# Startup constants reworked: embedding row sums and the bias-row broadcast moved to the tensor engine, input DMAs split over two queues, and the warm-up products rearranged

A Trainium2 kernel in raw Bass, reviewed for correctness before it was run.

## The reference

~~~python
import numpy as np
import jax
import jax.numpy as jnp
def _softmax(x, axis=-1):
    return jax.nn.softmax(x, axis=axis)
def _gelu(x):
    return jax.nn.gelu(x, approximate=True)
def _silu(x):
    return jax.nn.silu(x)
def _sigmoid(x):
    return jax.nn.sigmoid(x)
def _layernorm(x, axis=-1, eps=1e-05):
    m = jnp.mean(x, axis=axis, keepdims=True)
    v = jnp.var(x, axis=axis, keepdims=True)
    return (x - m) / jnp.sqrt(v + eps)
def _scatter_add(tgt, idx, src, axis=0):
    return tgt.at[idx].add(src)
def _segment_sum(src, seg, n):
    return jax.ops.segment_sum(src, seg, n)
kernel_name = 'mk_lm_tower_d1_tok_ids2048_r4_246ce0'
def setup_inputs(seed: int=0):
    np.random.seed(seed)
    _w = jnp.asarray
    def _rec_inputs():
        import jax
        import jax.numpy as jnp
        _rk = jax.random.key(seed)
        x = jax.random.randint(jax.random.fold_in(_rk, 1), (1, 2048), 0, 128, jnp.int32)
        return x
    x = _rec_inputs()
    def _L0_tok_setup():
        import jax, jax.numpy as jnp
        import numpy as np
        VOCAB = 128
        D_VIS = 512
        D_TXT = 512
        EPS = 1e-06
        VOCAB_OFFSET = 0
        def rms_norm(x, weight, eps):
            xf = x.astype(jnp.float32)
            var = jnp.mean(xf * xf, axis=-1, keepdims=True)
            normed = xf * jax.lax.rsqrt(var + eps)
            if weight is not None:
                normed = normed * weight.astype(jnp.float32)
            return normed.astype(x.dtype)
        key = jax.random.key(seed)
        k_ids, k_emb, k_w, k_proj = jax.random.split(key, 4)
        input_ids = jax.random.randint(k_ids, (8, 1024), 0, VOCAB, dtype=jnp.int64)
        emb_table = jax.random.normal(k_emb, (VOCAB, D_VIS), dtype=jnp.float32) * 0.02
        norm_weight = jnp.ones((D_VIS,), dtype=jnp.float32) + 0.01 * jax.random.normal(k_w, (D_VIS,), dtype=jnp.float32)
        proj_weight = jax.random.normal(k_proj, (D_TXT, D_VIS), dtype=jnp.float32) * 0.02
        return {'input_ids': input_ids, 'emb_table': emb_table, 'norm_weight': norm_weight, 'proj_weight': proj_weight}
    _L0_tok_all = _L0_tok_setup()
    _L0_tok_in = {k: v for k, v in _L0_tok_all.items() if k in ('emb_table', 'norm_weight', 'proj_weight')}
    del _L0_tok_all
    def _L0_attn_setup():
        import jax, jax.numpy as jnp
        import numpy as np
        B, S, H = (4, 512, 512)
        key = jax.random.key(seed)
        k1, k2, k3 = jax.random.split(key, 3)
        xav_qkv = float(np.sqrt(6.0 / (H + 3 * H)))
        xav_out = float(np.sqrt(6.0 / (H + H)))
        return {'hidden_states': jax.random.normal(k1, (B, S, H), dtype=jnp.float32), 'w_qkv': jax.random.uniform(k2, (3 * H, H), minval=-xav_qkv, maxval=xav_qkv, dtype=jnp.float32), 'b_qkv': jnp.zeros((3 * H,), dtype=jnp.float32), 'w_out': jax.random.uniform(k3, (H, H), minval=-xav_out, maxval=xav_out, dtype=jnp.float32), 'b_out': jnp.zeros((H,), dtype=jnp.float32)}
    _L0_attn_all = _L0_attn_setup()
    _L0_attn_in = {k: v for k, v in _L0_attn_all.items() if k in ('w_qkv', 'b_qkv', 'w_out', 'b_out')}
    del _L0_attn_all
    def _L0_ffn_setup():
        import jax, jax.numpy as jnp
        import numpy as np
        NUM_EXPERTS = 8
        TOP_K = 2
        HIDDEN = 512
        INTER = 704
        BSZ, SEQ = (4, 512)
        key = jax.random.key(seed)
        ks = jax.random.split(key, 6)
        s = 0.02
        return {'hidden_states': jax.random.normal(ks[0], (BSZ, SEQ, HIDDEN), jnp.float32), 'gate_w': jax.random.normal(ks[1], (NUM_EXPERTS, HIDDEN), jnp.float32) * s, 'gate_b': jnp.zeros((NUM_EXPERTS,), jnp.float32), 'expert_bias': jax.random.normal(ks[2], (NUM_EXPERTS,), jnp.float32) * 0.01, 'w_gate_up': jax.random.normal(ks[3], (NUM_EXPERTS, 2 * INTER, HIDDEN), jnp.float32) * s, 'w_down': jax.random.normal(ks[4], (NUM_EXPERTS, HIDDEN, INTER), jnp.float32) * s}
    _L0_ffn_all = _L0_ffn_setup()
    _L0_ffn_in = {k: v for k, v in _L0_ffn_all.items() if k in ('gate_w', 'gate_b', 'expert_bias', 'w_gate_up', 'w_down')}
    del _L0_ffn_all
    return {'x': x, 'L0_tok_emb_table': _L0_tok_in['emb_table'], 'L0_tok_norm_weight': _L0_tok_in['norm_weight'], 'L0_tok_proj_weight': _L0_tok_in['proj_weight'], 'L0_attn_w_qkv': _L0_attn_in['w_qkv'], 'L0_attn_b_qkv': _L0_attn_in['b_qkv'], 'L0_attn_w_out': _L0_attn_in['w_out'], 'L0_attn_b_out': _L0_attn_in['b_out'], 'L0_ffn_gate_w': _L0_ffn_in['gate_w'], 'L0_ffn_gate_b': _L0_ffn_in['gate_b'], 'L0_ffn_expert_bias': _L0_ffn_in['expert_bias'], 'L0_ffn_w_gate_up': _L0_ffn_in['w_gate_up'], 'L0_ffn_w_down': _L0_ffn_in['w_down']}
def reference(x, L0_tok_emb_table, L0_tok_norm_weight, L0_tok_proj_weight, L0_attn_w_qkv, L0_attn_b_qkv, L0_attn_w_out, L0_attn_b_out, L0_ffn_gate_w, L0_ffn_gate_b, L0_ffn_expert_bias, L0_ffn_w_gate_up, L0_ffn_w_down):
    import jax
    import jax.numpy as jnp
    def _L0_tok_ref(input_ids, emb_table, norm_weight, proj_weight):
        import jax, jax.numpy as jnp
        import numpy as np
        VOCAB = 128
        D_VIS = 512
        D_TXT = 512
        EPS = 1e-06
        VOCAB_OFFSET = 0
        def rms_norm(x, weight, eps):
            xf = x.astype(jnp.float32)
            var = jnp.mean(xf * xf, axis=-1, keepdims=True)
            normed = xf * jax.lax.rsqrt(var + eps)
            if weight is not None:
                normed = normed * weight.astype(jnp.float32)
            return normed.astype(x.dtype)
        hard_emb = emb_table[input_ids - VOCAB_OFFSET]
        hard_emb_norm = rms_norm(hard_emb, norm_weight, EPS)
        proj = jnp.einsum('bsd,ed->bse', hard_emb_norm, proj_weight)
        return rms_norm(proj, None, EPS)
    def _L0_attn_ref(hidden_states, w_qkv, b_qkv, w_out, b_out):
        import jax, jax.numpy as jnp
        import numpy as np
        B, S, H = (4, 512, 512)
        Bc, Sc, Hc = hidden_states.shape
        scaling = jnp.sqrt(jnp.asarray(Hc, hidden_states.dtype))
        qkv = jnp.einsum('bsh,oh->bso', hidden_states, w_qkv) + b_qkv
        q, k, v = jnp.split(qkv, 3, axis=-1)
        scores = jnp.einsum('bqh,bkh->bqk', q, k) / scaling
        probs = jax.nn.softmax(scores, axis=-1)
        context = jnp.einsum('bqk,bkh->bqh', probs, v)
        out = jnp.einsum('bsh,oh->bso', context, w_out) + b_out
        return out
    def _L0_ffn_ref(hidden_states, gate_w, gate_b, expert_bias, w_gate_up, w_down):
        import jax, jax.numpy as jnp
        import numpy as np
        NUM_EXPERTS = 8
        TOP_K = 2
        HIDDEN = 512
        INTER = 704
        BSZ, SEQ = (4, 512)
        bsz, seq_len, hidden_dim = hidden_states.shape
        x = hidden_states.reshape(-1, hidden_dim)
        T = x.shape[0]
        E = w_gate_up.shape[0]
        router_logits = x @ gate_w.T + gate_b
        routing = jax.nn.softmax(router_logits.astype(jnp.float32), axis=-1)
        routing = routing + expert_bias.astype(jnp.float32)
        topk_w, topk_idx = jax.lax.top_k(routing, TOP_K)
        topk_w = topk_w.astype(x.dtype)
        comb = jnp.zeros((T, E), x.dtype).at[jnp.arange(T)[:, None], topk_idx].add(topk_w)
        out = jnp.zeros_like(x)
        for e in range(E):
            gate_up = x @ w_gate_up[e].T
            g, u = jnp.split(gate_up, 2, axis=1)
            inter = jax.nn.silu(g) * u
            out = out + inter @ w_down[e].T * comb[:, e:e + 1]
        return out.reshape(bsz, seq_len, hidden_dim)
    h = _L0_tok_ref(x, L0_tok_emb_table, L0_tok_norm_weight, L0_tok_proj_weight)
    h = h + _L0_attn_ref(_layernorm(h, axis=-1), L0_attn_w_qkv, L0_attn_b_qkv, L0_attn_w_out, L0_attn_b_out)
    h = h + _L0_ffn_ref(_layernorm(h, axis=-1), L0_ffn_gate_w, L0_ffn_gate_b, L0_ffn_expert_bias, L0_ffn_w_gate_up, L0_ffn_w_down)
    return h
_drawn_inputs = setup_inputs
def setup_inputs(seed=0):
    import zlib
    import numpy as np
    out = dict(_drawn_inputs(seed))
    spreads = {'L0_attn_b_qkv': (0.0, 0.1), 'L0_attn_b_out': (0.0, 0.1), 'L0_ffn_gate_b': (0.0, 0.8)}
    factors = {'L0_tok_norm_weight': 5.666,
     'L0_ffn_gate_w': 4.07,
     'L0_ffn_expert_bias': 8.0,
     'L0_ffn_w_gate_up': 3.352,
     'L0_ffn_w_down': 3.355}
    for name, (base, spread) in spreads.items():
        noise = np.random.default_rng([zlib.crc32(name.encode()), seed]).standard_normal(out[name].shape)
        drawn = base * np.exp(spread * noise) if base else spread * noise
        out[name] = jnp.asarray(drawn.astype(out[name].dtype))
    for name, factor in factors.items():
        out[name] = (out[name] * factor).astype(out[name].dtype)
    return out
~~~

## The kernel before

This version passed the check below.

Parts that the change does not touch are left out, as marked.

~~~python
from contextlib import ExitStack
import concourse.bass as bass
from concourse import mybir
F32 = mybir.dt.float32
F32R = mybir.dt.float32r
I32 = mybir.dt.int32
BF16 = mybir.dt.bfloat16
ALU = mybir.AluOpType
ACT = mybir.ActivationFunctionType
AX = mybir.AxisListType
P = 128
BANK = 512
RMS_EPS = 1e-6
LN_EPS = 1e-5
ABSENT = -1e30
NO_EXPERT = -3e38
TAKEN = -1e38
WARM_UP = 6
def tower_program(nc, ids, emb, embT, cols, rows, projT, wqkvT, woT, gate_up, down, out):
    T = out.shape[0]
    D = emb.shape[1]
    DC = D // P
    TB = T // P
    EXPERTS, HALVES, _, _, _, HALF = gate_up.shape
    STEPS = EXPERTS * HALVES
    SPP = 2 * HALVES
    PAIRS = STEPS // SPP
    CHUNKS = SPP * HALF // P
    EDGE = [(s * HALF) // P for s in range(SPP + 1)]
    GROUP = [(EDGE[s], EDGE[s + 1]) for s in range(SPP)]
    GMAX = max(b - a for a, b in GROUP)
    GU = DC * 2 * HALF
    SCALE = float(D) ** -0.5
    assert emb.shape[0] == P and T % P == 0 and HALF * SPP == CHUNKS * P and D == BANK
    NW, BQKV, GW = 0, DC, DC + 3 * DC
    BO, GB, EB = 0, D, D + EXPERTS
    with ExitStack() as ctx:
        def sb(name, shape, dt=F32):
            return ctx.enter_context(nc.sbuf_tensor(name, shape, dt))
        def sem(name):
            return ctx.enter_context(nc.semaphore(name))
        raw_gu = sb("raw_gu", [P, SPP, GU])
        raw_dn = sb("raw_dn", [P, CHUNKS, D])
# ... lines 44 to 46 left out
        dn_lo = sb("dn_lo", [P, 2, GMAX, D], F32R)
        onehot = sb("onehot", [P, T], F32R)
        wk = sb("wk", [P, DC, D])
        wo = sb("wo", [P, DC, D])
        ident_b = sb("ident_b", [P, TB], BF16)
        zeros = sb("zeros", [P, 1], BF16)
        wv = raw_gu[:, 2, 0:DC * D].rearrange("p (c o) -> p c o", c=DC)
        embT_sb = raw_gu[:, 2, DC * D:DC * D + DC * P].rearrange("p (c v) -> p c v", c=DC)
        proj_sb = raw_gu[:, 3, 0:DC * D].rearrange("p (c o) -> p c o", c=DC)
        emb_sb = raw_gu[:, 3, DC * D:DC * D + D]
        late = raw_dn[:, GROUP[2][0]:, :].rearrange("p c d -> p (c d)")
        wq = late[:, 0:DC * D].rearrange("p (c o) -> p c o", c=DC)
        embT_w = late[:, DC * D:DC * D + DC * P].rearrange("p (c v) -> p c v", c=DC)
        BUF = DC * 2 * (HALF + EXPERTS)
        flat = "p a c g n -> p (a c g n)"
        wqkv_hi, wqkv_lo = (
            [gu.rearrange(flat)[:, 0:DC * D], gu.rearrange(flat)[:, BUF:BUF + DC * D],
             dn.rearrange("p a c d -> p (a c d)")[:, 0:DC * D]]
            for gu, dn in ((gu_hi[:, :, :, :, :], dn_hi[:, :, :, :]), (gu_lo[:, :, :, :, :], dn_lo[:, :, :, :])))
# ... lines 66 to 68 left out
            gu.rearrange(flat)[:, 0:GMAX * D].rearrange("p (c o) -> p c o", c=GMAX)
            for gu in (gu_hi[:, :, :, :, :], gu_lo[:, :, :, :, :]))
        last_interT_hi, last_interT_lo = (
            gu.rearrange(flat)[:, GMAX * D:GMAX * (D + P)].rearrange("p (c v) -> p c v", c=GMAX)
            for gu in (gu_hi[:, :, :, :, :], gu_lo[:, :, :, :, :]))
        out_sb = raw_gu[:, :, :].rearrange("p s n -> p (s n)")[:, 0:TB * D].rearrange("p (j d) -> p j d", j=TB)
        cols_sb = sb("cols_sb", [P, cols.shape[1]])
        gate_w = cols_sb[:, GW:GW + DC * EXPERTS].rearrange("p (c e) -> p c e", c=DC)
        rows_sb = sb("rows_sb", [P, rows.shape[1]])
        ids_sb = sb("ids_sb", [TB, P], I32)
        ids_f = sb("ids_f", [TB, 2, P])
        ids_b = sb("ids_b", [P, P], BF16)
        ident = sb("ident", [P, P])
        ident_r = sb("ident_r", [P, P], F32R)
        row_index = sb("row_index", [P, 1])
        exponent = sb("exponent", [P, 2])
        counts = sb("counts", [P, DC])
        count = sb("count", [P, 1])
        count_wide = sb("count_wide", [P, P])
        count_row = sb("count_row", [P, P])
        absent_row = sb("absent_row", [P, P])
        stat = sb("stat", [P, 64])
        h = sb("h", [P, D])
        hb = sb("hb", [P, D])
        x1 = sb("x1", [P, D])
        qkv = sb("qkv", [P, 3, D])
        x1T_hi = sb("x1T_hi", [P, DC, P], F32R)
        x1T_lo = sb("x1T_lo", [P, DC, P], F32R)
        qkvT = sb("qkvT", [P, 3, DC, P])
        vo = sb("vo", [P, D])
        score = sb("score", [P, P])
        prob = sb("prob", [P, P])
        probT = sb("probT", [P, P])
        h2 = sb("h2", [P, D])
# ... lines 103 to 120 left out
        ps_gu = ctx.enter_context(nc.psum_tensor("ps_gu", [P, 4, BANK], F32))
        ps_t = ctx.enter_context(nc.psum_tensor("ps_t", [P, 2, BANK], F32))
        ps_x = ctx.enter_context(nc.psum_tensor("ps_x", [P, BANK], F32))
        ps_acc = ctx.enter_context(nc.psum_tensor("ps_acc", [P, BANK], F32))
        vo_bank = [ps_gu[:, 3, 0:D // 2], ps_acc[:, 0:D // 2]]
        gather_bank = [ps_gu[:, 0], ps_gu[:, 1], ps_gu[:, 2], ps_gu[:, 3], ps_t[:, 0], ps_t[:, 1]]
        HW = D // 2
        half_cols = [slice(0, HW), slice(HW, D)]
        GATHERS = ([(0, 0, 1), (0, 1, 1)] + [(0, j, 2) for j in range(2, TB, 2)]
                   + [(1, j, 2) for j in range(0, TB, 2)])
        STORES = [[0], [1], [2], [3], [4, 5], [6], [7], [8], [9], [10], [11, 12], [13, 14], [15, 16]]
        assert TB == 16
        ids_in, cols_in, rows_in, emb_in, embT_in = (
            sem(n) for n in ("ids_in", "cols_in", "rows_in", "emb_in", "embT_in"))
        proj_in = [sem(f"proj_in{c}") for c in range(DC)]
        wv_in, wq_in, wk_in, wo_in = (sem(n) for n in ("wv_in", "wq_in", "wk_in", "wo_in"))
        gu_in = [sem(f"gu_in{s}") for s in range(SPP)]
        dn_in = [sem(f"dn_in{s}") for s in range(SPP)]
        zeroed, consts, zeros_ready = sem("zeroed"), sem("consts"), sem("zeros_ready")
        ids_fixed, ids_spread, onehot_ready = sem("ids_fixed"), sem("ids_spread"), sem("onehot_ready")
        counted, count_widened, count_spread, counts_ready = (
            sem(n) for n in ("counted", "count_widened", "count_spread", "counts_ready"))
        emb_squared, embT_scaled, projected = sem("emb_squared"), sem("embT_scaled"), sem("projected")
        moments, c0_ready, scale_step, scales_ready = (
            sem(n) for n in ("moments", "c0_ready", "scale_step", "scales_ready"))
        x1_ready, h_ready, hb_ready, x1_turned, x1T_hi_ready, x1T_lo_ready = (
            sem(n) for n in ("x1_ready", "h_ready", "hb_ready", "x1_turned", "x1T_hi_ready", "x1T_lo_ready"))
        wqkv_hi_done, wqkv_lo_done = sem("wqkv_hi_done"), sem("wqkv_lo_done")
        wk_last_lo_done = sem("wk_last_lo_done")
        gate_split = sem("gate_split")
        qkv_done, qkv_ready, q_turned, k_turned, v_turned, q_ready, k_ready, v_ready = (
            sem(n) for n in ("qkv_done", "qkv_ready", "q_turned", "k_turned", "v_turned",
# ... lines 153 to 196 left out
        def copy_out(eng, i, done):
            n, j, blocks = GATHERS[i]
            src = gather_bank[i % 6][:, 0:blocks * HW].rearrange("p (j d) -> p j d", j=blocks)
            eng.wait_ge(gathered, i + 1)
            if done is even_out:
                eng.activation(out_sb[:, j:j + blocks, half_cols[n]], src, ACT.Copy).then_inc(done, 1)
            else:
                eng.tensor_copy(out_sb[:, j:j + blocks, half_cols[n]], src).then_inc(done, 1)
        block = ctx.enter_context(nc.Block())
        @block.sync
        def _(sp):
            sp.dma_start(ids_sb[:], ids).then_inc(ids_in, 16)
            sp.dma_start(cols_sb[:], cols).then_inc(cols_in, 16)
            sp.dma_start(embT_sb, embT).then_inc(embT_in, 16)
            for c in range(DC):
                sp.dma_start(proj_sb[:, c], projT[:, c]).then_inc(proj_in[c], 16)
            for part, (dst, landed) in enumerate(((wv, wv_in), (wq, wq_in), (wk[:], wk_in))):
                sp.dma_start(dst, wqkvT[part]).then_inc(landed, 16)
                if part == 0:
                    sp.dma_start(emb_sb, emb).then_inc(emb_in, 16)
            sp.dma_start(wo[:], woT).then_inc(wo_in, 16)
            sp.dma_start(rows_sb[:], rows.to_broadcast([P, rows.shape[1]])).then_inc(rows_in, 16)
            def load_pair(pair):
                for s in range(SPP):
                    a, b = GROUP[s]
                    if isinstance(pair, int) and pair == 0:
                        if s == 2:
                            sp.wait_ge(wqkv_lo_done, DC)
                            sp.wait_ge(embT_scaled, 1)
                        if s == 3:
                            sp.wait_ge(projected, 1)
                            sp.wait_ge(emb_squared, 1)
                    pair_wait(sp, gu_hi_done, pair, SPP * DC, (s + 1 - SPP) * DC)
                    pair_wait(sp, gu_lo_done, pair, SPP * DC, (s + 1 - SPP) * DC)
                    sp.dma_start(raw_gu[:, s, :], gate_up_rows[pair * SPP + s]).then_inc(gu_in[s], 16)
                    if isinstance(pair, int) and pair == 0 and s >= 2:
                        sp.wait_ge(wqkv_lo_done, 2 * DC)
                        sp.wait_ge(projected, 1)
                    pair_wait(sp, dn_hi_done, pair, SPP, s + 1 - SPP)
                    pair_wait(sp, dn_lo_done, pair, SPP, s + 1 - SPP)
                    sp.dma_start(raw_dn[:, a:b, :], down[pair, :, a:b, :]).then_inc(dn_in[s], 16)
            gate_up_rows = gate_up.rearrange("e h p c g n -> (e h) p (c g n)")
            over_pairs(sp, load_pair)
            out_rows = out.rearrange("(p j) d -> p j d", j=TB)
            for loads in STORES:
                if any(i % 2 == 0 for i in loads):
                    sp.wait_ge(even_out, loads[-1] // 2 + 1)
                if any(i % 2 == 1 for i in loads):
                    sp.wait_ge(odd_out, (loads[-1] + 1) // 2)
                n, a, _ = GATHERS[loads[0]]
                b = GATHERS[loads[-1]][1] + GATHERS[loads[-1]][2]
                sp.dma_start(out_rows[:, a:b, half_cols[n]], out_sb[:, a:b, half_cols[n]]).then_inc(stored, 16)
            sp.wait_ge(stored, 16 * len(STORES))
        @block.gpsimd
        def _(pool):
            pool.memset(ident_b[:], 0.0).then_inc(zeroed, 1)
            pool.memset(ident[:], 0.0).then_inc(zeroed, 1)
            pool.wait_ge(zeroed, 2)
            for square, n in ((ident_b, TB), (ident, P)):
                pool.affine_select(out=square[:], in_=square[:], compare_op=ALU.not_equal, fill=1.0,
                                   base=0, pattern=[[-1, n]], channel_multiplier=1).then_inc(consts, 1)
            pool.iota(row_index[:], [[0, 1]], base=0, channel_multiplier=1,
                      allow_small_or_imprecise_dtypes=True).then_inc(consts, 1)
            pool.memset(exponent[:], -0.5).then_inc(consts, 1)
            pool.wait_ge(emb_squared, 1)
            pool.tensor_scalar(c0, sumsq, RMS_EPS / D, RMS_EPS * RMS_EPS, ALU.mult, ALU.add).then_inc(c0_ready, 1)
            pool.wait_ge(scale_step, 3)
            pool.wait_ge(consts, 4)
            pool.tensor_tensor(scales, u2, exponent[:], ALU.pow).then_inc(scales_ready, 1)
            pool.wait_ge(wqkv_hi_done, 3 * DC)
            pool.tensor_tensor(wqkv_lo[2][:, DC - 1], wk[:, DC - 1], wqkv_hi[2][:, DC - 1].bitcast(F32),
                               ALU.subtract).then_inc(wk_last_lo_done, 1)
            pool.wait_ge(h_ready, 1)
            pool.wait_ge(rows_in, 16)
            pool.tensor_tensor(hb[:], h[:], rows_sb[:, BO:BO + D], ALU.add).then_inc(hb_ready, 1)
            def split_pair(pair):
                if not isinstance(pair, int):
                    down_lo(pair - 1, SPP - 1)
                for s in range(SPP - 1):
                    if not (isinstance(pair, int) and pair == 0 and s == 0):
                        down_lo(pair, s)
            def down_lo(pair, s):
                a, b = GROUP[s]
# ... lines 280 to 287 left out
            pool.tensor_tensor(gu_lo[:, 0, 0, :, 0:HALF], gu_chunk(0, 0),
                               gu_hi[:, 0, 0, :, 0:HALF].bitcast(F32), ALU.subtract).then_inc(gu_lo_done, 1)
            pool.wait_ge(h2_hi_ready, 1)
            pool.tensor_tensor(h2_lo, h2[:], h2_hi.bitcast(F32), ALU.subtract).then_inc(h2_lo_ready, 1)
            pool.wait_ge(moments2, 2)
            pool.tensor_scalar(u3, mv2[:, 1:2], LN_EPS, float(D * D), ALU.add, ALU.mult).then_inc(moments2, 1)
            pool.wait_ge(moments2, 3)
            pool.tensor_tensor(k2, u3, exponent[:, 0:1], ALU.pow).then_inc(k2_ready, 1)
            pool.wait_ge(gu_hi_done, 2 * DC)
            pool.tensor_tensor(gu_lo[:, 1, DC - 1, :, 0:HALF], gu_chunk(1, DC - 1),
                               gu_hi[:, 1, DC - 1, :, 0:HALF].bitcast(F32), ALU.subtract).then_inc(pool_lo_done, 1)
            down_lo(0, 0)
            over_pairs(pool, split_pair)
        @block.scalar
        def _(act):
            def gu_hi_chunk(pair, s, c):
                buf = s % 2
                if c == 0:
                    act.wait_ge(gu_in[s], (pair + 1) * 16)
                    buffer_free(act, gu_summed, pair, s, qkv_done, s + 1)
                act.activation(gu_hi[:, buf, c, :, 0:HALF], gu_chunk(s, c), ACT.Copy).then_inc(gu_hi_done, 1)
            def down_hi(pair, s):
                a, b = GROUP[s]
                act.wait_ge(dn_in[s], (pair + 1) * 16)
                if is_last(pair, s):
                    act.wait_ge(gu_summed, STEPS - 1)
                    dst = last_dn_hi[:, 0:b - a, :]
                else:
                    buffer_free(act, down_summed, pair, s, qkv_done, 3)
                    dst = dn_hi[:, s % 2, 0:b - a, :]
                act.activation(dst, raw_dn[:, a:b, :], ACT.Copy).then_inc(dn_hi_done, 1)
            def silu_of(pair, s):
                pair_wait(act, gu_summed, pair, SPP, s + 1)
# ... lines 321 to 323 left out
            def interT_hi_of(pair, s):
# ... lines 325 to 331 left out
                act.activation(dst,
                               ps_t[:, s % 2, 0:(b - a) * P].rearrange("p (c v) -> p c v", v=P),
                               ACT.Copy).then_inc(turned_hi, 1)
            def qkv_hi(part, landed, chunks):
                act.wait_ge(landed, 16)
                for c in chunks:
                    act.activation(wqkv_hi[part][:, c], (wv, wq, wk)[part][:, c], ACT.Copy).then_inc(wqkv_hi_done, 1)
            def qkv_scaled(part):
                act.wait_ge(qkv_done, part + 1)
                act.activation(qkv[:, part], ps_gu[:, part], ACT.Copy, scale=k_x1).then_inc(qkv_ready, 1)
            act.wait_ge(consts, 2)
            act.activation(ident_r[:], ident[:], ACT.Copy).then_inc(ident_ready, 1)
            qkv_hi(0, wv_in, range(DC))
            act.wait_ge(x1_turned, 1)
            act.activation(x1T_hi[:, :, :], ps_t[:, 0].rearrange("p (c v) -> p c v", v=P),
                           ACT.Copy).then_inc(x1T_hi_ready, 1)
            act.wait_ge(emb_in, 16)
            act.activation(hb[:], emb_sb, ACT.Square, accum_out=sumsq).then_inc(emb_squared, 1)
            qkv_hi(1, wq_in, range(DC))
            act.wait_ge(scales_ready, 1)
            qkv_scaled(0)
            qkv_hi(2, wk_in, range(DC))
            act.wait_ge(x1_ready, 1)
            act.activation(h[:], ps_x[:], ACT.Copy, scale=s_h).then_inc(h_ready, 1)
            qkv_scaled(1)
            act.activation(gu_hi[:, 0, :, 0, HALF:], gate_w, ACT.Copy).then_inc(gate_split, 1)
            qkv_scaled(2)
            def vo_half(n):
                act.wait_ge(vo_done, n + 1)
                act.activation(vo[:, n * D // 2:(n + 1) * D // 2], vo_bank[n], ACT.Copy).then_inc(vo_ready, 1)
            gu_hi_chunk(0, 0, 0)
            vo_half(0)
# ... lines 364 to 370 left out
            act.wait_ge(h2_ready, 1)
            act.activation(h2_hi, h2[:], ACT.Copy).then_inc(h2_hi_ready, 1)
            act.wait_ge(x2_turned, 1)
            act.activation(x2T_hi[:, :, :], ps_t[:, 0].rearrange("p (c v) -> p c v", v=P),
                           ACT.Copy).then_inc(x2T_hi_ready, 1)
            for c in range(DC):
                gu_hi_chunk(0, 1, c)
            act.wait_ge(router_step, 2)
            act.activation(expd[:, 0:EXPERTS], logits[:, 0:EXPERTS], ACT.Exp, bias=lmax,
                           accum_out=lsum).then_inc(lexp_ready, 1)
            act.wait_ge(lexp_ready, 1)
            act.activation(spare[:, 0:1], lsum, ACT.Silu).then_inc(silu_table, 1)
# ... lines 383 to 412 left out
            act.wait_ge(half_summed, 1)
            act.activation(row_hi[:, half_cols[0]], ps_acc[:, half_cols[0]], ACT.Copy).then_inc(row_hi_ready, 1)
            for i in range(0, len(GATHERS), 2):
                copy_out(act, i, even_out)
                if i == 6:
                    act.wait_ge(right_joined, 2)
                    act.activation(row_hi[:, half_cols[1]], right, ACT.Copy).then_inc(row_hi_ready, 1)
        @block.vector
        def _(dve):
            def gu_lo_chunk(pair, s, c):
# ... lines 423 to 427 left out
                dve.tensor_tensor(gu_lo[:, buf, c, :, 0:HALF], gu_chunk(s, c),
                                  gu_hi[:, buf, c, :, 0:HALF].bitcast(F32), ALU.subtract).then_inc(gu_lo_done, 1)
            def inter_of(pair, s):
                if isinstance(pair, int):
# ... lines 432 to 437 left out
                dve.scalar_tensor_tensor(out=inter[:, s * HALF:(s + 1) * HALF], in0=silu[:, s % 2], scalar=weight,
                                         in1=ps_gu[:, 2 * (s % 2) + 1, 0:HALF], op0=ALU.mult,
                                         op1=ALU.mult).then_inc(inter_done, 1)
            def interT_lo_of(pair, s):
                a, b = GROUP[s]
# ... lines 443 to 448 left out
                dve.tensor_tensor(lo, ps_t[:, s % 2, 0:(b - a) * P].rearrange("p (c v) -> p c v", v=P),
                                  hi.bitcast(F32), ALU.subtract).then_inc(turned_lo, 1)
            dve.memset(zeros[:], 0.0).then_inc(zeros_ready, 1)
            dve.memset(ids_b[:], 0.0).then_inc(zeros_ready, 1)
            dve.wait_ge(ids_in, 16)
            dve.tensor_scalar(ids_f[:, 0], ids_sb[:], 0.0, float(P), ALU.is_lt, ALU.mult).then_inc(ids_fixed, 1)
            dve.wait_ge(ids_fixed, 1)
            dve.tensor_tensor(ids_f[:, 1], ids_f[:, 0], ids_sb[:], ALU.add).then_inc(ids_fixed, 1)
            dve.wait_ge(ids_fixed, 2)
            dve.wait_ge(zeros_ready, 2)
            dve.tensor_scalar(ids_b[0:TB, :], ids_f[:, 1], 0.0, float(P - 1), ALU.max, ALU.min).then_inc(ids_fixed, 1)
            dve.wait_ge(embT_in, 16)
            dve.wait_ge(cols_in, 16)
            dve.tensor_tensor(embT_w, embT_sb, cols_sb[:, NW:NW + DC, None].to_broadcast([P, DC, P]),
                              ALU.mult).then_inc(embT_scaled, 1)
            dve.wait_ge(consts, 4)
            for b in range(DC):
                dve.wait_ge(ids_spread, b + 1)
                dve.tensor_scalar(onehot[:, b * BANK:(b + 1) * BANK], ps_gu[:, b], row_index[:], 0.0,
                                  ALU.is_equal, ALU.add, accum_out=counts[:, b:b + 1]).then_inc(onehot_ready, 1)
            dve.wait_ge(projected, 1)
            dve.bn_stats(bn, ps_x[:]).then_inc(moments, 1)
            dve.wait_ge(moments, 1)
            dve.bn_aggr(mv, bn).then_inc(moments, 1)
            dve.wait_ge(moments, 2)
            dve.tensor_scalar(x1[:], ps_x[:], mean, None, ALU.subtract).then_inc(x1_ready, 1)
            dve.wait_ge(onehot_ready, 4)
            dve.tensor_reduce(count[:], counts[:], AX.X, ALU.add).then_inc(counted, 1)
            dve.wait_ge(counted, 1)
            dve.tensor_copy(count_wide[:], count[:, 0:1].to_broadcast([P, P])).then_inc(count_widened, 1)
            def qkv_lo(part, landed, chunks):
                dve.wait_ge(landed, 16)
                for c in chunks:
                    dve.wait_ge(wqkv_hi_done, part * DC + c + 1)
                    dve.tensor_tensor(wqkv_lo[part][:, c], (wv, wq, wk)[part][:, c],
                                      wqkv_hi[part][:, c].bitcast(F32), ALU.subtract).then_inc(wqkv_lo_done, 1)
            def add_bias(part, src, turned_part, ready):
                dve.wait_ge(turned_part, 1)
                bias = cols_sb[:, BQKV + part * DC:BQKV + (part + 1) * DC, None].to_broadcast([P, DC, P])
                dve.tensor_tensor(qkvT[:, part], src.rearrange("p (c v) -> p c v", v=P), bias,
                                  ALU.add).then_inc(ready, 1)
            qkv_lo(0, wv_in, range(2))
            dve.wait_ge(x1T_hi_ready, 1)
            dve.tensor_tensor(x1T_lo[:, :, :], ps_t[:, 0].rearrange("p (c v) -> p c v", v=P),
                              x1T_hi[:, :, :].bitcast(F32), ALU.subtract).then_inc(x1T_lo_ready, 1)
            qkv_lo(0, wv_in, range(2, DC))
            dve.wait_ge(c0_ready, 1)
            dve.tensor_tensor(v0, var, c0, ALU.add).then_inc(scale_step, 1)
            dve.wait_ge(scale_step, 1)
            dve.tensor_scalar(u2[:, 0:1], mean, mean, v0, ALU.mult, ALU.add).then_inc(scale_step, 1)
            dve.wait_ge(scale_step, 2)
            dve.tensor_scalar(u2[:, 1:2], u2[:, 0:1], LN_EPS, var, ALU.mult, ALU.add).then_inc(scale_step, 1)
            qkv_lo(1, wq_in, range(DC))
            qkv_lo(2, wk_in, range(2))
            add_bias(0, ps_gu[:, 0], v_turned, v_ready)
            qkv_lo(2, wk_in, range(2, DC - 1))
            dve.wait_ge(count_spread, 1)
            dve.tensor_copy(count_row[:], ps_t[:, 1, 0:P]).then_inc(counts_ready, 1)
            dve.tensor_scalar(absent_row[:], ps_t[:, 1, 0:P], 0.0, ABSENT, ALU.is_equal,
                              ALU.mult).then_inc(counts_ready, 1)
            add_bias(1, ps_gu[:, 1], q_turned, q_ready)
            dve.wait_ge(gate_split, 1)
# ... lines 511 to 515 left out
            dve.scalar_tensor_tensor(out=score[:], in0=ps_t[:, 1, 0:P], scalar=SCALE, in1=absent_row[:],
                                     op0=ALU.mult, op1=ALU.add).then_inc(softmax_step, 1)
            dve.wait_ge(softmax_step, 1)
            dve.tensor_reduce(nmax, score[:], AX.X, ALU.max, negate=True).then_inc(softmax_step, 1)
            dve.wait_ge(exp_ready, 1)
            dve.scalar_tensor_tensor(out=score[:], in0=prob[:], scalar=1.0, in1=count_row[:], op0=ALU.mult,
                                     op1=ALU.mult, accum_out=rsum).then_inc(prob_ready, 1)
            dve.wait_ge(prob_ready, 1)
            dve.reciprocal(rinv, rsum).then_inc(softmax_step, 1)
            dve.wait_ge(prob_turned, 1)
            dve.tensor_copy(probT[:], ps_t[:, 0, 0:P]).then_inc(probT_ready, 1)
            dve.wait_ge(gu_lo_done, 1)
            gu_lo_chunk(0, 0, 1)
# ... lines 529 to 531 left out
            dve.scalar_tensor_tensor(out=h2[:], in0=ps_x[:], scalar=rinv, in1=hb[:], op0=ALU.mult,
                                     op1=ALU.add, accum_out=h2_sum).then_inc(h2_ready, 1)
            dve.wait_ge(h2_ready, 1)
            dve.tensor_scalar(x2[:], h2[:], float(D), h2_sum, ALU.mult, ALU.subtract).then_inc(x2_ready, 1)
            dve.bn_stats(bn2, h2[:]).then_inc(moments2, 1)
            dve.wait_ge(moments2, 1)
# ... lines 538 to 565 left out
            dve.scalar_tensor_tensor(out=expd[:, 0:EXPERTS], in0=marked[:, 0:EXPERTS], scalar=TAKEN / 2,
                                     in1=routing[:, 0:EXPERTS], op0=ALU.is_lt, op1=ALU.mult).then_inc(router_step, 1)
            dve.wait_ge(router_step, 8)
            dve.tensor_scalar(comb[:, 0:EXPERTS], expd[:, 0:EXPERTS], k2, None, ALU.mult).then_inc(router_step, 1)
            gu_lo_chunk(0, 1, 2)
            dve.wait_ge(pool_lo_done, 1)
# ... lines 572 to 608 left out
            for i in range(1, len(GATHERS), 2):
                copy_out(dve, i, odd_out)
                if i == 5:
                    dve.wait_ge(half_summed, 2)
                    dve.tensor_copy(right, ps_x[:, 0:HW]).then_inc(right_joined, 1)
                    dve.wait_ge(right_joined, 1)
                    dve.tensor_tensor(right, right, ps_acc[:, half_cols[1]], ALU.add).then_inc(right_joined, 1)
                if i == 7:
                    dve.wait_ge(row_hi_ready, 2)
                    dve.tensor_tensor(row_lo[:, half_cols[1]], right, row_hi[:, half_cols[1]].bitcast(F32),
                                      ALU.subtract).then_inc(row_lo_ready, 1)
        @block.tensor
        def _(pe):
            def turn(dst, src, done):
                for c in range(DC):
                    ins = pe.transpose(dst[:, c * P:(c + 1) * P], src[:, c * P:(c + 1) * P], ident[:])
                ins.then_inc(done, 1)
            def keep_busy(products):
                for n in range(products):
                    pe.matmul(ps_acc[:], zeros[:].to_broadcast([P, P]), zeros[:].to_broadcast([P, BANK]),
                              start=True, stop=True)
            pe.wait_ge(zeros_ready, 1)
            keep_busy(WARM_UP)
            pe.wait_ge(ids_fixed, 3)
            pe.wait_ge(consts, 1)
            for j in range(TB):
                ins = pe.matmul(ps_gu[:, j // 4, (j % 4) * P:(j % 4 + 1) * P],
                                ident_b[:, j:j + 1].to_broadcast([P, P]), ids_b[:], start=True, stop=True)
                if j % 4 == 3:
                    ins.then_inc(ids_spread, 1)
            pe.wait_ge(embT_scaled, 1)
            for c in range(DC):
                pe.wait_ge(proj_in[c], 16)
                ins = pe.matmul(ps_x[:], embT_w[:, c], proj_sb[:, c], start=(c == 0), stop=(c == DC - 1))
            ins.then_inc(projected, 1)
            keep_busy(8)
            pe.wait_ge(x1_ready, 1)
            pe.wait_ge(consts, 2)
            turn(ps_t[:, 0], x1[:], x1_turned)
            pe.wait_ge(count_widened, 1)
            pe.matmul(ps_t[:, 1, 0:P], count_wide[:], ident[:], start=True, stop=True).then_inc(count_spread, 1)
            keep_busy(2)
            pe.wait_ge(x1T_hi_ready, 1)
            pe.wait_ge(onehot_ready, 4)
            def project(part, between=None):
                for n, (x, w) in enumerate(((x1T_hi, wqkv_hi), (x1T_lo, wqkv_hi), (x1T_hi, wqkv_lo))):
                    if n == 1:
                        pe.wait_ge(x1T_lo_ready, 1)
                    if n == 2 and between:
                        between()
                    for c in range(DC):
                        if n == 2 and part == 2 and c == DC - 1:
                            pe.wait_ge(wk_last_lo_done, 1)
                        else:
                            pe.wait_ge((wqkv_hi_done, wqkv_hi_done, wqkv_lo_done)[n], part * DC + c + 1)
                        ins = pe.matmul(ps_gu[:, part], x[:, c], w[part][:, c], start=(n == 0 and c == 0),
                                        stop=(n == 2 and c == DC - 1))
                ins.then_inc(qkv_done, 1)
            def turn_part(part, done):
                pe.wait_ge(qkv_ready, part + 1)
                turn(ps_gu[:, part], qkv[:, part], done)
            project(0)
            project(1, between=lambda: turn_part(0, v_turned))
            project(2, between=lambda: turn_part(1, q_turned))
            pe.wait_ge(wo_in, 16)
            pe.wait_ge(v_ready, 1)
            for n in range(2):
                for c in range(DC):
                    ins = pe.matmul(vo_bank[n], qkvT[:, 0, c], wo[:, c, n * D // 2:(n + 1) * D // 2],
                                    start=(c == 0), stop=(c == DC - 1))
                    if n == 0 and c == 1:
                        turn_part(2, k_turned)
                ins.then_inc(vo_done, 1)
                if n == 0:
                    pe.wait_ge(q_ready, 1)
                    pe.wait_ge(k_ready, 1)
                    pe.wait_ge(counts_ready, 2)
                    for c in range(DC):
                        ins = pe.matmul(ps_t[:, 1, 0:P], qkvT[:, 1, c], qkvT[:, 2, c],
                                        start=(c == 0), stop=(c == DC - 1))
                    ins.then_inc(scored, 1)
            pe.wait_ge(prob_ready, 1)
            pe.transpose(ps_t[:, 0, 0:P], score[:], ident[:]).then_inc(prob_turned, 1)
            pe.wait_ge(probT_ready, 1)
            pe.wait_ge(h_ready, 1)
            for n in range(2):
                pe.wait_ge(vo_ready, n + 1)
                ins = pe.matmul(ps_x[:, n * D // 2:(n + 1) * D // 2], probT[:], vo[:, n * D // 2:(n + 1) * D // 2],
                                start=True, stop=True)
            ins.then_inc(attended, 1)
            keep_busy(7)
            pe.wait_ge(x2_ready, 1)
# ... lines 701 to 705 left out
            def gate_up_sum(pair, s, chunks):
# ... lines 707 to 717 left out
                if DC - 1 in chunks:
                    ins.then_inc(gu_summed, 1)
            def first_gate_up_sum():
                for g in range(2):
                    n_cols = HALF + EXPERTS * (g == 0)
                    for n, (x, w) in enumerate(((x2T_hi, gu_hi), (x2T_lo, gu_hi), (x2T_hi, gu_lo))):
# ... lines 724 to 726 left out
                        for c in range(DC):
                            if g == 0 and n != 1:
                                pe.wait_ge((gu_hi_done, None, gu_lo_done)[n], c + 1)
                            ins = pe.matmul(ps_gu[:, g, 0:n_cols], x[:, c], w[:, 0, c, g, 0:n_cols],
                                            start=(c == 0 and n == 0), stop=(c == DC - 1 and n == 2))
                    ins.then_inc((routed, gu_summed)[g], 1)
            def turn_inter(pair, s):
                a, b = GROUP[s]
# ... lines 735 to 792 left out
            for i, (n, first, blocks) in enumerate(GATHERS):
# ... lines 794 to 797 left out
                for k in range(blocks):
                    token = (first + k) * P
                    for part in (row_hi, row_lo):
                        ins = pe.matmul(gather_bank[i % 6][:, k * HW:(k + 1) * HW], onehot[:, token:token + P],
                                        part[:, half_cols[n]], start=(part is row_hi), stop=(part is row_lo))
                ins.then_inc(gathered, 1)
                if i == 5:
                    down_products(ps_x[:, 0:HW], half_cols[1], SPP - 1, last=True,
                                  stop=True).then_inc(half_summed, 1)
def before(pair, s, n, steps=4):
    return (pair, s - n) if s >= n else (pair - 1, s - n + steps)
def kernel(**inputs):
# ... lines 810 to 814 left out
    T, D = x.shape[1], emb.shape[1]
    DC, TB = D // P, T // P
    w_gu, w_dn = a["L0_ffn_w_gate_up"], a["L0_ffn_w_down"]
    E, I = w_gu.shape[0], w_dn.shape[2]
    H = 2
    half = I // H
    def chunked(m):
        return m.reshape(DC, P, m.shape[1]).transpose(1, 0, 2)
    wq, wk, wv = np.split(a["L0_attn_w_qkv"], 3)
    bq, bk, bv = np.split(a["L0_attn_b_qkv"], 3)
    def column(v):
        return v.reshape(-1, P).T
    data = {
        "ids": x.reshape(P, TB).T,
        "emb": emb,
        "embT": chunked(emb.T),
        "cols": np.concatenate([column(a["L0_tok_norm_weight"]), column(bv), column(bq), column(bk),
                                chunked(a["L0_ffn_gate_w"].T).reshape(P, DC * E)], axis=1),
        "rows": np.concatenate([a["L0_attn_b_out"], a["L0_ffn_gate_b"], a["L0_ffn_expert_bias"]])[None, :],
        "projT": chunked(a["L0_tok_proj_weight"].T),
        "wqkvT": np.stack([chunked(w.T) for w in (wv, wq, wk)]),
        "woT": chunked(a["L0_attn_w_out"].T),
        "gate_up": w_gu.reshape(E, 2, H, half, DC, P).transpose(0, 2, 5, 4, 1, 3),
        "down": w_dn.transpose(0, 2, 1).reshape(E // 2, 2 * I // P, P, D).transpose(0, 2, 1, 3),
# ... lines 839 to 841 left out
    aps = [nc.dram_tensor(k, v.shape, mybir.dt.from_np(v.dtype), kind="ExternalInput").ap() for k, v in data.items()]
    out = nc.dram_tensor("out", (T, D), F32, kind="ExternalOutput").ap()
# ... lines 844 to 847 left out
~~~

## The change

The change drops the separate `emb` input. The row sums of squares now come from the transposed table already on chip: ScalarE squares it and four fp32 matmuls against a column of ones sum it. The bias rows are loaded once as a single partition and spread to all 128 by one-row matmuls, which replaces a broadcasting DMA. The small loads move to the ScalarE queue, and the filler products that keep TensorE busy are placed around the new work.

~~~diff
--- before.py
+++ after.py
@@ -15,12 +15,12 @@
 ABSENT = -1e30
 NO_EXPERT = -3e38
 TAKEN = -1e38
 WARM_UP = 6
-def tower_program(nc, ids, emb, embT, cols, rows, projT, wqkvT, woT, gate_up, down, out):
+def tower_program(nc, ids, embT, cols, rows, projT, wqkvT, woT, gate_up, down, out):
     T = out.shape[0]
-    D = emb.shape[1]
-    DC = D // P
+    DC = embT.shape[1]
+    D = DC * P
     TB = T // P
     EXPERTS, HALVES, _, _, _, HALF = gate_up.shape
     STEPS = EXPERTS * HALVES
     SPP = 2 * HALVES
@@ -30,9 +30,9 @@
     GROUP = [(EDGE[s], EDGE[s + 1]) for s in range(SPP)]
     GMAX = max(b - a for a, b in GROUP)
     GU = DC * 2 * HALF
     SCALE = float(D) ** -0.5
-    assert emb.shape[0] == P and T % P == 0 and HALF * SPP == CHUNKS * P and D == BANK
+    assert embT.shape[2] == P and T % P == 0 and HALF * SPP == CHUNKS * P and D == BANK
     NW, BQKV, GW = 0, DC, DC + 3 * DC
     BO, GB, EB = 0, D, D + EXPERTS
     with ExitStack() as ctx:
         def sb(name, shape, dt=F32):
@@ -52,9 +52,9 @@
         zeros = sb("zeros", [P, 1], BF16)
         wv = raw_gu[:, 2, 0:DC * D].rearrange("p (c o) -> p c o", c=DC)
         embT_sb = raw_gu[:, 2, DC * D:DC * D + DC * P].rearrange("p (c v) -> p c v", c=DC)
         proj_sb = raw_gu[:, 3, 0:DC * D].rearrange("p (c o) -> p c o", c=DC)
-        emb_sb = raw_gu[:, 3, DC * D:DC * D + D]
+        row_sb = raw_gu[0:1, 3, DC * D:DC * D + rows.shape[1]]
         late = raw_dn[:, GROUP[2][0]:, :].rearrange("p c d -> p (c d)")
         wq = late[:, 0:DC * D].rearrange("p (c o) -> p c o", c=DC)
         embT_w = late[:, DC * D:DC * D + DC * P].rearrange("p (c v) -> p c v", c=DC)
         BUF = DC * 2 * (HALF + EXPERTS)
@@ -74,8 +74,9 @@
         out_sb = raw_gu[:, :, :].rearrange("p s n -> p (s n)")[:, 0:TB * D].rearrange("p (j d) -> p j d", j=TB)
         cols_sb = sb("cols_sb", [P, cols.shape[1]])
         gate_w = cols_sb[:, GW:GW + DC * EXPERTS].rearrange("p (c e) -> p c e", c=DC)
         rows_sb = sb("rows_sb", [P, rows.shape[1]])
+        ones = sb("ones", [P, 1])
         ids_sb = sb("ids_sb", [TB, P], I32)
         ids_f = sb("ids_f", [TB, 2, P])
         ids_b = sb("ids_b", [P, P], BF16)
         ident = sb("ident", [P, P])
@@ -89,8 +90,9 @@
         absent_row = sb("absent_row", [P, P])
         stat = sb("stat", [P, 64])
         h = sb("h", [P, D])
         hb = sb("hb", [P, D])
+        embT_sq = hb[:].rearrange("p (c v) -> p c v", c=DC)
         x1 = sb("x1", [P, D])
         qkv = sb("qkv", [P, 3, D])
         x1T_hi = sb("x1T_hi", [P, DC, P], F32R)
         x1T_lo = sb("x1T_lo", [P, DC, P], F32R)
@@ -129,19 +131,20 @@
         GATHERS = ([(0, 0, 1), (0, 1, 1)] + [(0, j, 2) for j in range(2, TB, 2)]
                    + [(1, j, 2) for j in range(0, TB, 2)])
         STORES = [[0], [1], [2], [3], [4, 5], [6], [7], [8], [9], [10], [11, 12], [13, 14], [15, 16]]
         assert TB == 16
-        ids_in, cols_in, rows_in, emb_in, embT_in = (
-            sem(n) for n in ("ids_in", "cols_in", "rows_in", "emb_in", "embT_in"))
+        ids_in, cols_in, rows_in, embT_in = (sem(n) for n in ("ids_in", "cols_in", "rows_in", "embT_in"))
         proj_in = [sem(f"proj_in{c}") for c in range(DC)]
         wv_in, wq_in, wk_in, wo_in = (sem(n) for n in ("wv_in", "wq_in", "wk_in", "wo_in"))
         gu_in = [sem(f"gu_in{s}") for s in range(SPP)]
         dn_in = [sem(f"dn_in{s}") for s in range(SPP)]
         zeroed, consts, zeros_ready = sem("zeroed"), sem("consts"), sem("zeros_ready")
         ids_fixed, ids_spread, onehot_ready = sem("ids_fixed"), sem("ids_spread"), sem("onehot_ready")
         counted, count_widened, count_spread, counts_ready = (
             sem(n) for n in ("counted", "count_widened", "count_spread", "counts_ready"))
-        emb_squared, embT_scaled, projected = sem("emb_squared"), sem("embT_scaled"), sem("projected")
+        embT_squared, sumsq_done, embT_scaled, projected = (
+            sem(n) for n in ("embT_squared", "sumsq_done", "embT_scaled", "projected"))
+        rows_spread, rows_ready = sem("rows_spread"), sem("rows_ready")
         moments, c0_ready, scale_step, scales_ready = (
             sem(n) for n in ("moments", "c0_ready", "scale_step", "scales_ready"))
         x1_ready, h_ready, hb_ready, x1_turned, x1T_hi_ready, x1T_lo_ready = (
             sem(n) for n in ("x1_ready", "h_ready", "hb_ready", "x1_turned", "x1T_hi_ready", "x1T_lo_ready"))
@@ -204,29 +207,25 @@
                 eng.tensor_copy(out_sb[:, j:j + blocks, half_cols[n]], src).then_inc(done, 1)
         block = ctx.enter_context(nc.Block())
         @block.sync
         def _(sp):
-            sp.dma_start(ids_sb[:], ids).then_inc(ids_in, 16)
-            sp.dma_start(cols_sb[:], cols).then_inc(cols_in, 16)
             sp.dma_start(embT_sb, embT).then_inc(embT_in, 16)
             for c in range(DC):
                 sp.dma_start(proj_sb[:, c], projT[:, c]).then_inc(proj_in[c], 16)
             for part, (dst, landed) in enumerate(((wv, wv_in), (wq, wq_in), (wk[:], wk_in))):
                 sp.dma_start(dst, wqkvT[part]).then_inc(landed, 16)
-                if part == 0:
-                    sp.dma_start(emb_sb, emb).then_inc(emb_in, 16)
             sp.dma_start(wo[:], woT).then_inc(wo_in, 16)
-            sp.dma_start(rows_sb[:], rows.to_broadcast([P, rows.shape[1]])).then_inc(rows_in, 16)
             def load_pair(pair):
                 for s in range(SPP):
                     a, b = GROUP[s]
                     if isinstance(pair, int) and pair == 0:
                         if s == 2:
                             sp.wait_ge(wqkv_lo_done, DC)
                             sp.wait_ge(embT_scaled, 1)
+                            sp.wait_ge(embT_squared, 1)
                         if s == 3:
                             sp.wait_ge(projected, 1)
-                            sp.wait_ge(emb_squared, 1)
+                            sp.wait_ge(rows_spread, 1)
                     pair_wait(sp, gu_hi_done, pair, SPP * DC, (s + 1 - SPP) * DC)
                     pair_wait(sp, gu_lo_done, pair, SPP * DC, (s + 1 - SPP) * DC)
                     sp.dma_start(raw_gu[:, s, :], gate_up_rows[pair * SPP + s]).then_inc(gu_in[s], 16)
                     if isinstance(pair, int) and pair == 0 and s >= 2:
@@ -257,18 +256,17 @@
                                    base=0, pattern=[[-1, n]], channel_multiplier=1).then_inc(consts, 1)
             pool.iota(row_index[:], [[0, 1]], base=0, channel_multiplier=1,
                       allow_small_or_imprecise_dtypes=True).then_inc(consts, 1)
             pool.memset(exponent[:], -0.5).then_inc(consts, 1)
-            pool.wait_ge(emb_squared, 1)
-            pool.tensor_scalar(c0, sumsq, RMS_EPS / D, RMS_EPS * RMS_EPS, ALU.mult, ALU.add).then_inc(c0_ready, 1)
+            pool.memset(ones[:], 1.0).then_inc(consts, 1)
             pool.wait_ge(scale_step, 3)
             pool.wait_ge(consts, 4)
             pool.tensor_tensor(scales, u2, exponent[:], ALU.pow).then_inc(scales_ready, 1)
             pool.wait_ge(wqkv_hi_done, 3 * DC)
             pool.tensor_tensor(wqkv_lo[2][:, DC - 1], wk[:, DC - 1], wqkv_hi[2][:, DC - 1].bitcast(F32),
                                ALU.subtract).then_inc(wk_last_lo_done, 1)
             pool.wait_ge(h_ready, 1)
-            pool.wait_ge(rows_in, 16)
+            pool.wait_ge(rows_ready, 1)
             pool.tensor_tensor(hb[:], h[:], rows_sb[:, BO:BO + D], ALU.add).then_inc(hb_ready, 1)
             def split_pair(pair):
                 if not isinstance(pair, int):
                     down_lo(pair - 1, SPP - 1)
@@ -299,8 +297,11 @@
             down_lo(0, 0)
             over_pairs(pool, split_pair)
         @block.scalar
         def _(act):
+            act.dma_start(ids_sb[:], ids).then_inc(ids_in, 16)
+            act.dma_start(cols_sb[:], cols).then_inc(cols_in, 16)
+            act.dma_start(row_sb, rows).then_inc(rows_in, 16)
             def gu_hi_chunk(pair, s, c):
                 buf = s % 2
                 if c == 0:
                     act.wait_ge(gu_in[s], (pair + 1) * 16)
@@ -338,16 +339,19 @@
                     act.activation(wqkv_hi[part][:, c], (wv, wq, wk)[part][:, c], ACT.Copy).then_inc(wqkv_hi_done, 1)
             def qkv_scaled(part):
                 act.wait_ge(qkv_done, part + 1)
                 act.activation(qkv[:, part], ps_gu[:, part], ACT.Copy, scale=k_x1).then_inc(qkv_ready, 1)
+            act.wait_ge(embT_in, 16)
+            act.activation(embT_sq, embT_sb, ACT.Square).then_inc(embT_squared, 1)
             act.wait_ge(consts, 2)
             act.activation(ident_r[:], ident[:], ACT.Copy).then_inc(ident_ready, 1)
             qkv_hi(0, wv_in, range(DC))
             act.wait_ge(x1_turned, 1)
             act.activation(x1T_hi[:, :, :], ps_t[:, 0].rearrange("p (c v) -> p c v", v=P),
                            ACT.Copy).then_inc(x1T_hi_ready, 1)
-            act.wait_ge(emb_in, 16)
-            act.activation(hb[:], emb_sb, ACT.Square, accum_out=sumsq).then_inc(emb_squared, 1)
+            act.wait_ge(rows_spread, 1)
+            act.activation(rows_sb[:, 0:D], ps_acc[:], ACT.Copy).then_inc(rows_ready, 1)
+            act.activation(rows_sb[:, D:], ps_gu[:, 3, 0:2 * EXPERTS], ACT.Copy).then_inc(rows_ready, 1)
             qkv_hi(1, wq_in, range(DC))
             act.wait_ge(scales_ready, 1)
             qkv_scaled(0)
             qkv_hi(2, wk_in, range(DC))
@@ -471,8 +475,11 @@
             dve.wait_ge(moments, 1)
             dve.bn_aggr(mv, bn).then_inc(moments, 1)
             dve.wait_ge(moments, 2)
             dve.tensor_scalar(x1[:], ps_x[:], mean, None, ALU.subtract).then_inc(x1_ready, 1)
+            dve.wait_ge(sumsq_done, 1)
+            dve.tensor_scalar(c0, ps_t[:, 1, P:P + 1], RMS_EPS / D, RMS_EPS * RMS_EPS, ALU.mult,
+                              ALU.add).then_inc(c0_ready, 1)
             dve.wait_ge(onehot_ready, 4)
             dve.tensor_reduce(count[:], counts[:], AX.X, ALU.add).then_inc(counted, 1)
             dve.wait_ge(counted, 1)
             dve.tensor_copy(count_wide[:], count[:, 0:1].to_broadcast([P, P])).then_inc(count_widened, 1)
@@ -622,11 +629,22 @@
             def turn(dst, src, done):
                 for c in range(DC):
                     ins = pe.transpose(dst[:, c * P:(c + 1) * P], src[:, c * P:(c + 1) * P], ident[:])
                 ins.then_inc(done, 1)
-            def keep_busy(products):
+            def spread_constants():
+                pe.wait_ge(consts, 5)
+                pe.wait_ge(embT_squared, 1)
+                for c in range(DC):
+                    ins = pe.matmul(ps_t[:, 1, P:P + 1], embT_sq[:, c], ones[:], start=(c == 0), stop=(c == DC - 1))
+                ins.then_inc(sumsq_done, 1)
+                pe.wait_ge(rows_in, 16)
+                pe.wait_ge(onehot_ready, 4)
+                pe.matmul(ps_gu[:, 3, 0:2 * EXPERTS], ones[0:1, :].to_broadcast([1, P]), row_sb[:, D:], start=True, stop=True)
+                pe.matmul(ps_acc[:], ones[0:1, :].to_broadcast([1, P]), row_sb[:, 0:D], start=True,
+                          stop=True).then_inc(rows_spread, 1)
+            def keep_busy(products, bank=ps_acc):
                 for n in range(products):
-                    pe.matmul(ps_acc[:], zeros[:].to_broadcast([P, P]), zeros[:].to_broadcast([P, BANK]),
+                    pe.matmul(bank[:, 0:BANK], zeros[:].to_broadcast([P, P]), zeros[:].to_broadcast([P, BANK]),
                               start=True, stop=True)
             pe.wait_ge(zeros_ready, 1)
             keep_busy(WARM_UP)
             pe.wait_ge(ids_fixed, 3)
@@ -640,15 +658,16 @@
             for c in range(DC):
                 pe.wait_ge(proj_in[c], 16)
                 ins = pe.matmul(ps_x[:], embT_w[:, c], proj_sb[:, c], start=(c == 0), stop=(c == DC - 1))
             ins.then_inc(projected, 1)
-            keep_busy(8)
+            keep_busy(4)
+            spread_constants()
             pe.wait_ge(x1_ready, 1)
             pe.wait_ge(consts, 2)
             turn(ps_t[:, 0], x1[:], x1_turned)
+            keep_busy(2, ps_t[:, 1])
             pe.wait_ge(count_widened, 1)
             pe.matmul(ps_t[:, 1, 0:P], count_wide[:], ident[:], start=True, stop=True).then_inc(count_spread, 1)
-            keep_busy(2)
             pe.wait_ge(x1T_hi_ready, 1)
             pe.wait_ge(onehot_ready, 4)
             def project(part, between=None):
                 for n, (x, w) in enumerate(((x1T_hi, wqkv_hi), (x1T_lo, wqkv_hi), (x1T_hi, wqkv_lo))):
@@ -671,8 +690,9 @@
             project(1, between=lambda: turn_part(0, v_turned))
             project(2, between=lambda: turn_part(1, q_turned))
             pe.wait_ge(wo_in, 16)
             pe.wait_ge(v_ready, 1)
+            pe.wait_ge(rows_ready, 2)
             for n in range(2):
                 for c in range(DC):
                     ins = pe.matmul(vo_bank[n], qkvT[:, 0, c], wo[:, c, n * D // 2:(n + 1) * D // 2],
                                     start=(c == 0), stop=(c == DC - 1))
@@ -825,9 +845,8 @@
     def column(v):
         return v.reshape(-1, P).T
     data = {
         "ids": x.reshape(P, TB).T,
-        "emb": emb,
         "embT": chunked(emb.T),
         "cols": np.concatenate([column(a["L0_tok_norm_weight"]), column(bv), column(bq), column(bk),
                                 chunked(a["L0_ffn_gate_w"].T).reshape(P, DC * E)], axis=1),
         "rows": np.concatenate([a["L0_attn_b_out"], a["L0_ffn_gate_b"], a["L0_ffn_expert_bias"]])[None, :],
~~~

## The check

The check is the build for the chip, then a run in the instruction-level simulator with its race detector on. The run must end, and the outputs must be finite and agree with the reference within bounds. The ways it can end:

A. it passes
B. a data race: two accesses to the same memory (SBUF, PSUM or DRAM) that nothing orders, a PSUM bank conflict among them
C. a semaphore race: a wait that different increments can meet, or an increment or clear that is not ordered with a wait and can change what the wait sees
D. deadlock or hang: instructions wait on each other for ever, whether the build finds the cycle, the simulator stops, or the run times out
E. NaN or inf turns up in an output or on the way
F. wrong values: finite, but they differ from the reference by more than the check allows
G. a read of memory that was never written or still holds another tile's data, or an access out of bounds
H. the build refuses the kernel: no space, an operand or instruction that the hardware rules do not allow, or a check of the builder such as low-precision accumulation
I. the chip stops the program with an error

## The review, before the run

**Least trusted: `ps_t` bank 1 around the new filler.** The sum of squares is written by TensorE to `ps_t[:, 1, P:P + 1]` and signalled by `sumsq_done`. VectorE reads it in `dve.tensor_scalar(c0, ps_t[:, 1, P:P + 1], ...)`. The next TensorE write over that column is `keep_busy(2, ps_t[:, 1])`, which covers columns 0 to 511 with zeros.

Between `spread_constants()` and that filler TensorE waits only for `x1_ready >= 1` and `consts >= 2`. On VectorE the order is: write `x1` (which raises `x1_ready`), wait `sumsq_done`, then read the sum. `x1_ready` is therefore raised before the read. The read's own signal, `c0_ready`, is waited on only by VectorE.

The first TensorE wait that implies the read is `pe.wait_ge(count_widened, 1)`, and it stands after the filler. The old filler stood after that wait and wrote `ps_acc`. Now a zeroing write and a VectorE read of the same column in one bank are unordered.

In practice four fp32 transposes separate `x1_ready` from the filler, and the read is one element per partition. The values would probably survive, but only timing protects them. The Trainium skill's PSUM page also makes a TensorE write beside a VectorE access in one bank and quadrant a collision.

**Other places, checked:**
- `hb` as `embT_sq`: ScalarE writes it and TensorE reads it after `embT_squared`. GpSimd overwrites it after `h_ready`. The chain `sumsq_done`, `c0_ready`, `scale_step`, `scales_ready`, `h_ready` puts the read first. Safe.
- `ps_acc`: the row spread is read by ScalarE after `rows_spread`. The next write is `vo_bank[1]`, behind `pe.wait_ge(rows_ready, 2)`. Safe.
- `ps_gu[:, 3, 0:16]`: the old id spread is consumed before `pe.wait_ge(onehot_ready, 4)`. The next write is `vo_bank[0]`, also behind `rows_ready` 2. `project` uses banks 0 to 2. Safe.
- `row_sb`: elements 2048 to 2575 of 2816, past `proj_sb`, which ends at 2048. SP overwrites slot 3 only after `projected` and `rows_spread`. Safe.
- `embT_sb`: both readers, `embT_scaled` and `embT_squared`, are waited on before slot 2 is reloaded. Safe.
- `rows_sb`: GpSimd needs only the first 512 columns and waits for `rows_ready` 1. The router columns are ordered through TensorE's wait for 2 and later signals to VectorE. Safe.
- `consts`: five GpSimd increments in order. The wait for 5 covers `ones`; the waits for 1, 2 and 4 keep their meaning.
- `c0` has its own `c0_ready` wait before `v0` uses it. Safe.

**Progress.** `spread_constants` needs `consts` 5, `embT_squared`, `rows_in` 16 and `onehot_ready` 4. None depends on later TensorE work. VectorE's wait on `sumsq_done` and ScalarE's on `rows_spread` follow TensorE work already possible. No cycle.

**Shapes and numerics.** `embT_sq[:, c]` is [d, v], so the product with `ones` gives one sum per vocabulary row on partition v, as `c0` needs. The row width is 512 + 8 + 8 = 528, and 2 * EXPERTS = 16 fits the tail. The one-row fp32 products multiply by 1.0. The argument order of `tower_program` matches `data` without `emb`. The stride-0 fp32 stationary operand is new, since earlier broadcasts were bf16, but no rule in the skill pages forbids it.

Chances: A 13%, B 77%, C 1%, D 2%, E 1%, F 2%, G 1%, H 3%, I 0%.

Forecast: B

## The result

The version failed with a data race.

~~~text
PsumBankConflict: PSUM bank conflict (core 0): PE WRITE(ps_t) and the earlier DVE READ(ps_t) both use PSUM bank 5, partitions 0-31, and nothing orders them: the earlier instruction is DVE instruction #14 and engine PE is only synchronized with DVE instructions through #13. Two engines may not access one 2048-byte PSUM bank within the same 32-partition quadrant at the same time, reads included and whether or not their bytes overlap (here partitions 0-127 on DVE and 0-127 on PE): the bank is one single-ported RAM per partition and the hardware does not arbitrate. On trn2 the NEFF runs to completion and NRT reports TRAINIUM_NC_ERROR_TYPE_PSUM_COLLISION (NRT_EXEC_COMPLETED_WITH_ERR, code 1004), a colliding read can return corrupted data and a colliding Activation or DVE write is mostly dropped; measured for every pairing of a PE write, an Activation read or write and a DVE read or write in one block, clean across quadrants and across banks. Order the two with a semaphore wait, or put them on different banks. (neuron-cc's scheduler fences such pairs, in a pass concourse does not run; Tile serializes the accesses to each PSUM bank.)
Prior Instruction I-600 : DVE TensorScalarPtr wait:S[sumsq_done]>=1 out=[dt.float32@stat_set+1:[[64, 128], [1, 1]]] in=[dt.float32@ps_t_set+640:[[1024, 128], [1, 1]], 0.000000001953125, 0.000000000001] op0=AluOpType.mult reverse0=False op1=AluOpType.add reverse1=False apply_transpose=False is_tensor_scalar_addr=False is_scalar_tensor_tensor=False is_tensor_tensor_scan=False negate_second_output=False  update:S[c0_ready]++1
Current Instruction I-1047 :  PE Matmult out=[dt.float32@ps_t_set+512:[[1024, 128], [1, 512]]] in=[dt.bfloat16@zeros_set:[[1, 128], [0, 512]], dt.bfloat16@zeros_set:[[1, 128], [0, 128]]] start_tensor_calc=True stop_tensor_calc=True tile_size=(128, 128) tile_position=(0, 0) 
~~~

## The repair

A later version passed the same check. Against the failing version:

~~~diff
--- before.py
+++ after.py
@@ -658,19 +658,19 @@
             for c in range(DC):
                 pe.wait_ge(proj_in[c], 16)
                 ins = pe.matmul(ps_x[:], embT_w[:, c], proj_sb[:, c], start=(c == 0), stop=(c == DC - 1))
             ins.then_inc(projected, 1)
             keep_busy(4)
             spread_constants()
             pe.wait_ge(x1_ready, 1)
             pe.wait_ge(consts, 2)
             turn(ps_t[:, 0], x1[:], x1_turned)
-            keep_busy(2, ps_t[:, 1])
+            keep_busy(2, ps_gu[:, 0])
             pe.wait_ge(count_widened, 1)
             pe.matmul(ps_t[:, 1, 0:P], count_wide[:], ident[:], start=True, stop=True).then_inc(count_spread, 1)
             pe.wait_ge(x1T_hi_ready, 1)
             pe.wait_ge(onehot_ready, 4)
             def project(part, between=None):
                 for n, (x, w) in enumerate(((x1T_hi, wqkv_hi), (x1T_lo, wqkv_hi), (x1T_hi, wqkv_lo))):
                     if n == 1:
                         pe.wait_ge(x1T_lo_ready, 1)
                     if n == 2 and between:
~~~

## Why

The fault is a missing order between a VectorE read and the TensorE write that follows it in the same PSUM bank.

The changed code puts a new value in `ps_t[:, 1]`. In `spread_constants()` four matmuls write `ps_t[:, 1, P:P + 1]` and raise `sumsq_done`. VectorE waits for that and reads the column in `dve.tensor_scalar(c0, ps_t[:, 1, P:P + 1], ...)`. This covers write before read.

Nothing covers read before the next write. That write is `keep_busy(2, ps_t[:, 1])`, which puts zeros into all 512 columns of the bank, column 128 included.

Before the filler, in code order, TensorE's last wait that touches VectorE is `pe.wait_ge(x1_ready, 1)`. VectorE raises `x1_ready` in the instruction just before the `c0` read.

The message's numbers agree. Counting VectorE instructions without waits gives:
- two memsets: 1 and 2
- three id fixes: 3 to 5
- `embT_w`: 6
- four `onehot` instructions: 7 to 10
- `bn_stats`: 11
- `bn_aggr`: 12
- `x1`: 13
- the `c0` read: 14

TensorE is "only synchronized with DVE instructions through #13", and the conflicting read is "#14". The printed offsets fit too: the filler writes from `ps_t_set+512`, the start of the second bank, and the read is at `ps_t_set+640`, which is 512 + 128.

The read's own signal, `c0_ready`, is waited on by VectorE, in `dve.wait_ge(c0_ready, 1)`. The first TensorE wait that implies the read is `pe.wait_ge(count_widened, 1)`. VectorE raises `count_widened` two instructions after the `c0` read, but TensorE reaches that wait only after the filler.

In the passing version the two-product filler stood after that wait and wrote `ps_acc`. In the changed version `ps_acc` holds the spread row until ScalarE has copied it out, so an unguarded filler there would have been unordered with a ScalarE read instead.

The repair is one line: the filler goes to `ps_gu[:, 0]`. This cures the fault and does not merely silence the check.
- Bank 0 of `ps_gu` last held spread ids, read by the first `onehot` instruction. TensorE has already passed `pe.wait_ge(onehot_ready, 4)` inside `spread_constants()`.
- The next writer of that bank is `project(0)`, on TensorE itself. Its first matmul has `start` true, so the filler's zeros are discarded.
- The next TensorE write to `ps_t[:, 1]` is now the `count_wide` matmul, which already stood behind `pe.wait_ge(count_widened, 1)`, and that wait comes after the read.

The repaired version passed the same check. The ScalarE queue for the small loads, the squared table in `hb`, the `rows_ready` chain and the dropped `emb` input are unchanged in the repair, and neither access of the conflicting pair is among them. A TensorE wait on `c0_ready` before the old filler should also order the pair; not run.

The evidence does not settle whether the two accesses ever overlap in time. Four fp32 transposes stand between the `x1_ready` wait and the filler. Nor does it show what a failing run would output. A read of the filler's zero alone would hardly show. By the input scales, the sum is near 512 × 0.02² ≈ 0.2, so `c0` is near 4e-10. It is added to a variance near 512 × (0.02 × 5.666 × 0.02)² ≈ 2.6e-3. This is an estimate, not run, and it does not bound what a colliding read could return.

## On a chip

It can do harm on a chip if the two accesses coincide: the Trainium skill's page "PSUM — Partial Sum Buffer" says a TensorE write and a VectorE access in one bank and quadrant are not arbitrated, raise `PSUM_COLLISION` with status 1004, and can give the reader wrong data. The code leaves only the duration of four transposes between them, and nothing shown says whether they would meet in a real run.

## The review in hindsight

The review named the fault and the right letter. The deciding step was to ask which TensorE wait implies the `c0` read, rather than only whether the read waits for its data. It observed that "`x1_ready` is therefore raised before the read", that `c0_ready` is waited on only by VectorE, and that `count_widened` stands after the filler.

It also compared the filler's old place and bank with the new ones, which showed that the protection had been lost. The message confirms this exact pair, with synchronisation ending one VectorE instruction too early.

Its safe lines on `ps_acc`, `ps_gu[:, 3]`, `hb` and `row_sb` agree with the repair, which left all of them alone and passed.

## What to carry to other kernels

When a value is placed in a PSUM bank, look up the next write to that bank by any engine other than the reader, the producer of the value included, and find the wait that proves the read is over; a signal for write before read says nothing of this. A semaphore raised by the instruction just before the read does not cover the read.
Filler matmuls are real writes: when one is moved or pointed at another bank, check it against every other engine's access to that whole bank, since disjoint columns do not separate two engines. Before giving filler a bank, check that TensorE has already waited for the bank's last readers, that nothing in the bank is still needed, and that the next writer discards the filler's zeros, as `project(0)` does in the repair.
